# Destination of the elementwise product in the row-maximum reduction, with its scratch tile and dtype constant removed

A Trainium2 kernel in raw Bass, reviewed for correctness before it was run.

## The reference

~~~python
import numpy as np
import jax
import jax.numpy as jnp
def _softmax(x, axis=-1):
    return jax.nn.softmax(x, axis=axis)
def _gelu(x):
    return jax.nn.gelu(x, approximate=True)
def _silu(x):
    return jax.nn.silu(x)
def _sigmoid(x):
    return jax.nn.sigmoid(x)
def _layernorm(x, axis=-1, eps=1e-05):
    m = jnp.mean(x, axis=axis, keepdims=True)
    v = jnp.var(x, axis=axis, keepdims=True)
    return (x - m) / jnp.sqrt(v + eps)
def _scatter_add(tgt, idx, src, axis=0):
    return tgt.at[idx].add(src)
def _segment_sum(src, seg, n):
    return jax.ops.segment_sum(src, seg, n)
kernel_name = 'mk_adj_resnorm_d1_adj_r2_4fe635'
def setup_inputs(seed: int=0):
    np.random.seed(seed)
    _w = jnp.asarray
    def _rec_inputs():
        import jax
        import jax.numpy as jnp
        _gk = jax.random.key(seed)
        x = 7.22e-05 + 1 * jax.random.normal(jax.random.fold_in(_gk, 1), (32, 256, 256), jnp.float32)
        _a = jax.random.bernoulli(jax.random.fold_in(_gk, 2), 0.0625, (32, 256, 256))
        _a = jnp.logical_or(_a, jnp.swapaxes(_a, -1, -2))
        _a = jnp.logical_or(_a, jnp.eye(256, dtype=bool))
        _af = _a.astype(jnp.float32)
        _af = _af * jax.random.uniform(jax.random.fold_in(_gk, 3), (32, 256, 256), jnp.float32, 0.05, 1)
        adj = _af
        return (x, adj)
    x, adj = _rec_inputs()
    def _L0_gnn_setup():
        import jax, jax.numpy as jnp
        import numpy as np
        EMBED_DIM = 256
        NUM_HEADS = 8
        HEAD_DIM = EMBED_DIM // NUM_HEADS
        SCALE = HEAD_DIM ** (-0.5)
        B, S = (16, 512)
        key = jax.random.key(seed)
        ks = jax.random.split(key, 12)
        init = lambda k, shape: jax.random.normal(k, shape, dtype=jnp.float32) * EMBED_DIM ** (-0.5)
        return {'x': jax.random.normal(ks[0], (B, S, EMBED_DIM), dtype=jnp.float32), 'adj_matrix': jax.random.uniform(ks[1], (B, S, S), dtype=jnp.float32), 'bond_matrix': jax.random.uniform(ks[2], (B, S, S), dtype=jnp.float32), 'Wq': init(ks[3], (EMBED_DIM, EMBED_DIM)), 'bq': jnp.zeros((EMBED_DIM,), jnp.float32), 'Wk': init(ks[4], (EMBED_DIM, EMBED_DIM)), 'bk': jnp.zeros((EMBED_DIM,), jnp.float32), 'Wv': init(ks[5], (EMBED_DIM, EMBED_DIM)), 'bv': jnp.zeros((EMBED_DIM,), jnp.float32), 'Wo': init(ks[6], (EMBED_DIM, EMBED_DIM)), 'bo': jnp.zeros((EMBED_DIM,), jnp.float32), 'seq_len': S}
    _L0_gnn_all = _L0_gnn_setup()
    _L0_gnn_in = {k: v for k, v in _L0_gnn_all.items() if k in ('Wq', 'bq', 'Wk', 'bk', 'Wv', 'bv', 'Wo', 'bo')}
    del _L0_gnn_all
    return {'x': x, 'adj': adj, 'L0_gnn_Wq': _L0_gnn_in['Wq'], 'L0_gnn_bq': _L0_gnn_in['bq'], 'L0_gnn_Wk': _L0_gnn_in['Wk'], 'L0_gnn_bk': _L0_gnn_in['bk'], 'L0_gnn_Wv': _L0_gnn_in['Wv'], 'L0_gnn_bv': _L0_gnn_in['bv'], 'L0_gnn_Wo': _L0_gnn_in['Wo'], 'L0_gnn_bo': _L0_gnn_in['bo']}
def reference(x, adj, L0_gnn_Wq, L0_gnn_bq, L0_gnn_Wk, L0_gnn_bk, L0_gnn_Wv, L0_gnn_bv, L0_gnn_Wo, L0_gnn_bo):
    import jax
    import jax.numpy as jnp
    def _L0_gnn_ref(x, adj_matrix, bond_matrix, Wq, bq, Wk, bk, Wv, bv, Wo, bo, seq_len):
        import jax, jax.numpy as jnp
        import numpy as np
        EMBED_DIM = 256
        NUM_HEADS = 8
        HEAD_DIM = EMBED_DIM // NUM_HEADS
        SCALE = HEAD_DIM ** (-0.5)
        B, S = (16, 512)
        b = x.shape[0]
        def proj(W, bias):
            y = jnp.einsum('bse,fe->bsf', x, W) + bias
            return y.reshape(b, seq_len, NUM_HEADS, HEAD_DIM).transpose(0, 2, 1, 3)
        q, k, v = (proj(Wq, bq), proj(Wk, bk), proj(Wv, bv))
        scores = jnp.einsum('bhqd,bhkd->bhqk', q, k) * SCALE
        mask = (adj_matrix + bond_matrix)[:, None, :, :]
        scores = scores * mask
        attn = jax.nn.softmax(scores, axis=-1)
        ctx = jnp.einsum('bhqk,bhkd->bhqd', attn, v)
        ctx = ctx.transpose(0, 2, 1, 3).reshape(b, seq_len, EMBED_DIM)
        return jnp.einsum('bse,fe->bsf', ctx, Wo) + bo
    x = _layernorm(x + _L0_gnn_ref(x, adj, adj, L0_gnn_Wq, L0_gnn_bq, L0_gnn_Wk, L0_gnn_bk, L0_gnn_Wv, L0_gnn_bv, L0_gnn_Wo, L0_gnn_bo, 256), axis=-1)
    return x
_drawn_inputs = setup_inputs
def setup_inputs(seed=0):
    import zlib
    import numpy as np
    out = dict(_drawn_inputs(seed))
    spreads = {'L0_gnn_bq': (0.0, 0.457),
     'L0_gnn_bk': (0.0, 0.57),
     'L0_gnn_bv': (0.0, 0.1),
     'L0_gnn_bo': (0.0, 0.1)}
    factors = {}
    for name, (base, spread) in spreads.items():
        noise = np.random.default_rng([zlib.crc32(name.encode()), seed]).standard_normal(out[name].shape)
        drawn = base * np.exp(spread * noise) if base else spread * noise
        out[name] = jnp.asarray(drawn.astype(out[name].dtype))
    for name, factor in factors.items():
        out[name] = (out[name] * factor).astype(out[name].dtype)
    return out
~~~

## The kernel before

This version failed with a data race:

~~~text
RaceCondition: Single-core race (core 0)
WRITE(unused) without proper synchronization with prior op WRITE(unused) which is DVE instruction #6, but this WRITE is only synchronized with DVE instructions through #5.
Prior Instruction I-2053 : DVE TENSOR_TENSOR_REDUCE_MULT_MAX out=[dt.bfloat16@unused_set:[[512, 128], [1, 256]], dt.float32@top_set:[[32, 128], [1, 1]]] in=[dt.float32@row_bank0_set:[[512, 128], [1, 256]], dt.float32@adj_rows_set:[[2048, 128], [1, 256]], -340282340000000000000000000000000000000, 1] isa_opcode=174 verify=True op_name=TENSOR_TENSOR_REDUCE_MULT_MAX rd1_en=True subdim=0 shape=CustomDveShape.TTSS imm2=0.0 row=1 perf_max=0 stateful=False 
Current Instruction I-2057 : DVE TENSOR_TENSOR_REDUCE_MULT_MAX out=[dt.bfloat16@unused_set:[[512, 128], [1, 256]], dt.float32@top_set+1:[[32, 128], [1, 1]]] in=[dt.float32@row_bank1_set:[[512, 128], [1, 256]], dt.float32@adj_rows_set:[[2048, 128], [1, 256]], -340282340000000000000000000000000000000, 1] isa_opcode=174 verify=True op_name=TENSOR_TENSOR_REDUCE_MULT_MAX rd1_en=True subdim=0 shape=CustomDveShape.TTSS imm2=0.0 row=1 perf_max=0 stateful=False 
~~~

~~~python
from contextlib import ExitStack
import concourse.bass as bass
from concourse import mybir
from concourse.alu_op_type import AluOpType as ALU
ACT = mybir.ActivationFunctionType
F32 = mybir.dt.float32
F32R = mybir.dt.float32r
BF16 = mybir.dt.bfloat16
P = 128
B, S, E = 32, 256, 256
H, D = 8, 32
T = S // P
J = P // D
PAIRS = B // 2
LOW = 64
ROWS = LOW + H
EPS = 1e-5
LOWEST = -3.4028234e38
BODY = 4
FIRST = 3
LOOPS = 6
KQ_SLOTS = {1: 0, 2: 1, 4: 2, 5: 3}
V_SLOTS = {1: 0, 5: 1}
COLUMN_BANKS = 3
BANK_AGE = {0: 2, 1: 2, 2: 5}
def build(nc, x, x_t, adj, adj_t, wq, wk, wv, wo, bq, bk, bv, bo, out):
    ctx = ExitStack()
    with ctx:
        def sb(name, shape, dt=F32):
            return ctx.enter_context(nc.sbuf_tensor(name, shape, dt))
        def bank(name):
            return ctx.enter_context(nc.psum_tensor(name, [P, 512], F32))
        def sem(name):
            return ctx.enter_context(nc.semaphore(name))
        xt = sb("xt", [P, 2, T, 2, S])
        xr = sb("xr", [P, 2, 2, T, E])
        adj_rows = sb("adj_rows", [P, 2, 2, T, S])
        adj_cols = sb("adj_cols", [P, 2, 2, T, S])
        w_q, w_k, w_v, w_o = (sb(f"w_{n}", [P, T, E]) for n in "qkvo")
        b_q, b_k, b_v = (sb(f"b_{n}", [P, T]) for n in "qkv")
        b_o = sb("b_o", [1, E])
        bias = sb("bias", [P, E])
        whole = sb("whole", [P, 2, 512])
        parts = sb("parts", [P, 2, 4, T * 512], F32R)
        stack = sb("stack", [P, 2, 2, J, T * 512], F32R)
        v = sb("v", [P, 2, 2, T, E])
        top = sb("top", [P, 2, T, H])
        cut_top = sb("cut_top", [P, 2, T, ROWS], F32R)
        shift = sb("shift", [ROWS, S], F32R)
        pick = sb("pick", [ROWS, H, P], F32R)
        unused = sb("unused", [P, 2, S], BF16)
        probs = sb("probs", [P, H, T * S])
        folded = sb("folded", [P, H, S])
        inverse = sb("inverse", [P, S])
        context = sb("context", [P, 2, S])
        y = sb("y", [P, T, E])
        stats = sb("stats", [P, T, 6])
        mean_var = sb("mean_var", [P, T, 2])
        scale = sb("scale", [P, 4, T])
        result = sb("result", [P, 2, T, E])
        ident = sb("ident", [P, P])
        ones = sb("ones", [P, P])
        draft = probs[0:ROWS, 0:2, :].rearrange("p a (b k) -> p (a b) k", k=P)
        row_bank = [bank(f"row_bank{n}") for n in range(2)]
        col_bank = [bank(f"col_bank{n}") for n in range(COLUMN_BANKS)]
        ctx_bank = bank("ctx_bank")
        proj_bank = bank("proj_bank")
        out_bank = bank("out_bank")
        weights_in = sem("weights_in")
        xt_in, x_in, adj_in, adj_t_in, stored = (
            [sem(f"{name}{n}") for n in range(2)] for name in ("xt_in", "x_in", "adj_in", "adj_t_in", "stored"))
        stacked = [sem(f"stacked{j}") for j in range(J)]
        cleared, drafted, constants = sem("cleared"), sem("drafted"), sem("constants")
        picked = sem("picked")
        bias_made, bias_ready = sem("bias_made"), sem("bias_ready")
        kq_made, kq_high, kq_low = sem("kq_made"), sem("kq_high"), sem("kq_low")
        v_made, v_ready = sem("v_made"), sem("v_ready")
        rows_made, rows_used = sem("rows_made"), sem("rows_used")
        top_high, top_cut, top_turned, shift_ready = (
            sem("top_high"), sem("top_cut"), sem("top_turned"), sem("shift_ready"))
        cols_made, masked, shifted, probs_ready = (
            sem("cols_made"), sem("masked"), sem("shifted"), sem("probs_ready"))
        folded_ready = sem("folded_ready")
        ctx_made, inverted, ctx_ready = sem("ctx_made"), sem("inverted"), sem("ctx_ready")
        out_made, y_ready, stats_ready, mean_ready = (
            sem("out_made"), sem("y_ready"), sem("stats_ready"), sem("mean_ready"))
        var_added, sd_inverted, scale_ready = sem("var_added"), sem("sd_inverted"), sem("scale_ready")
        passed_dve, passed_pool = sem("passed_dve"), sem("passed_pool")
        x_ready, result_ready = sem("x_ready"), sem("result_ready")
        def flat(tile):
            return tile.rearrange("p a b c -> p (a b c)")
        out_d = out.rearrange("b (t p) e -> b p t e", p=P)
        def wait(eng, what, value):
            if not isinstance(value, int) or value > 0:
                eng.wait_ge(what, value)
        def head(pair, which, o, b):
            j, t = o // T, o % T
            return stack[:, pair % 2, which, j, t * 512 + b * S:t * 512 + (b + 1) * S]
        def stand_apart(eng, passed):
            eng.sem_inc(passed, 1)
        turn = []
        def run_steps(eng, step):
            for g in range(-3, FIRST):
                step(g, g)
            with eng.Fori(0, LOOPS) as u:
                turn.append(u)
                for k in range(FIRST, FIRST + BODY):
                    step(u * BODY + k, k)
            for g in range(FIRST + LOOPS * BODY, B + 2):
                step(g, g)
        def todo(g, k):
            loop = not isinstance(g, int)
            return {
                "rows": loop or 0 <= g + 1 < B,
                "cols": loop or 0 <= g < B,
                "before": loop or 0 <= g - 1 < B,
                "second": loop or 0 <= g - 2 < B,
                "kq": k % 2 == 1 and (loop or (g + 3) // 2 < PAIRS),
                "v": k % 2 == 0 and (loop or (g + 2) // 2 < PAIRS),
            }
        def half(g, k, add):
            return (g + add) // 2 if isinstance(g, int) else turn[-1] * (BODY // 2) + (k + add) // 2
        def nth(pair, kp):
            return pair // 2 if isinstance(pair, int) else turn[-1] + kp // 2
        block = ctx.enter_context(nc.Block())
        @block.sync
        def _(sp):
            for tile, dram in ((w_k, wk), (w_q, wq), (w_v, wv), (w_o, wo)):
                sp.dma_start(tile[:], dram).then_inc(weights_in, 16)
            for tile, dram in ((b_q, bq), (b_k, bk), (b_v, bv), (b_o, bo)):
                sp.dma_start(tile[:], dram).then_inc(weights_in, 16)
            sp.dma_start(flat(xt[:, 0]), x_t[0]).then_inc(xt_in[0], 16)
            def step(g, k):
                if not todo(g, k)["kq"]:
                    return
                pair, kp = half(g, k, 3), (k + 3) // 2
                if not isinstance(g, int) or g + 5 < 2 * PAIRS:
                    wait(sp, v_made, 2 * pair)
                    sp.dma_start(flat(xt[:, (kp + 1) % 2]), x_t[pair + 1]).then_inc(xt_in[(kp + 1) % 2], 16)
                for which in range(2):
                    wait(sp, kq_low, 4 * pair + 2 * which + 2)
                    for j in range(J):
                        wait(sp, cols_made, 8 * g + 2 * j + 2)
                        for group in range(J):
                            part = group % 2 if which == 0 else group // 2
                            sp.dma_start(stack[D * group:D * (group + 1), kp % 2, which, j, :].bitcast(F32),
                                         parts[D * j:D * (j + 1), kp % 2, 2 * which + part, :].bitcast(F32)
                                         ).then_inc(stacked[j], 16)
            run_steps(sp, step)
        @block.tensor
        def _(pe):
            def rows(n, kn, o):
                if o % T == 0:
                    pe.wait_ge(stacked[o // T], half(n, kn, -(kn % 2)) * (8 * 16) + 8 * 16)
                wait(pe, rows_used, 8 * n + o - 1)
                q, key = head(kn // 2, 1, o, kn % 2), head(kn // 2, 0, o, kn % 2)
                for t in range(T):
                    last = nc.tensor.matmul(row_bank[o % 2][:, t * S:(t + 1) * S], q[:, t * P:(t + 1) * P], key,
                                            start=(t == 0), stop=True, skip_group_check=True)
                last.then_inc(rows_made, 1)
            def cols(g, k, o):
                wait(pe, probs_ready, 8 * g + o - BANK_AGE.get(o, COLUMN_BANKS) + 1)
                q, key = head(k // 2, 1, o, k % 2), head(k // 2, 0, o, k % 2)
                for t in range(T):
                    last = nc.tensor.matmul(col_bank[o % COLUMN_BANKS][:, t * S:(t + 1) * S],
                                            key[:, t * P:(t + 1) * P], q,
                                            start=(t == 0), stop=True, skip_group_check=True)
                last.then_inc(cols_made, 1)
            def subtract_top(g, o):
                if o == 0:
                    pe.wait_ge(shift_ready, g + 1)
                pe.wait_ge(masked, 8 * g + o + 1)
                nc.tensor.matmul(col_bank[o % COLUMN_BANKS][:], pick[:, o, :],
                                 shift[:].unsqueeze(1).to_broadcast([ROWS, T, S]),
                                 start=False, stop=True, skip_group_check=True).then_inc(shifted, 1)
            def turn_top(g, k):
                pe.wait_ge(top_cut, g + 1)
                wait(pe, y_ready, g - 1)
                for t in range(T):
                    last = nc.tensor.transpose(out_bank[0:ROWS, t * P:(t + 1) * P],
                                               cut_top[:, k % 2, t, :].bitcast(F32), ident[:])
                last.then_inc(top_turned, 1)
            def project_kq(pair, kp, c):
                w = w_k if c < 2 else w_q
                if c == 0:
                    pe.wait_ge(xt_in[kp % 2], nth(pair, kp) * 16 + 16)
                    wait(pe, v_ready, 2 * pair)
                else:
                    pe.wait_ge(kq_high, 4 * pair + c)
                for t in range(T):
                    last = nc.tensor.matmul(proj_bank[:], w[:, t, (c % 2) * P:(c % 2 + 1) * P],
                                            xt[:, kp % 2, t].rearrange("p b s -> p (b s)"),
                                            start=(t == 0), stop=(t == T - 1))
                last.then_inc(kq_made, 1)
            def project_v(pair, kp, b):
                if b == 0:
                    pe.wait_ge(kq_high, 4 * pair + 4)
                else:
                    pe.wait_ge(v_ready, 2 * pair + 1)
                for n in range(T):
                    for t in range(T):
                        last = nc.tensor.matmul(proj_bank[:, n * E:(n + 1) * E],
                                                xt[:, kp % 2, t, b, n * P:(n + 1) * P], w_v[:, t, :],
                                                start=(n == 0 and t == 0), stop=(t == T - 1),
                                                skip_group_check=True)
                last.then_inc(v_made, 1)
            def weigh_v(g, k, half_):
                if half_ == 0:
                    pe.wait_ge(v_ready, g + 1)
                wait(pe, ctx_ready, 2 * g + half_)
                pe.wait_ge(folded_ready, 4 * g + 2 * half_ + 2)
                heads = range(J * half_, J * half_ + J)
                for t in range(T):
                    for o in heads:
                        c = D * (o % J)
                        nc.tensor.matmul(ctx_bank[c:c + D, 0:S], v[:, (k // 2) % 2, k % 2, t, o * D:(o + 1) * D],
                                         probs[:, o, t * S:(t + 1) * S], start=(t == 0), stop=(t == T - 1),
                                         tile_position=(0, c))
                for o in heads:
                    c = D * (o % J)
                    last = nc.tensor.matmul(ctx_bank[c:c + D, S:2 * S], ones[:, 0:D], folded[:, o, :],
                                            start=True, stop=True, tile_position=(0, c))
                last.then_inc(ctx_made, 1)
            def project_out(g):
                pe.wait_ge(ctx_ready, 2 * g + 2)
                if isinstance(g, int) and g + 1 == B:
                    pe.wait_ge(y_ready, g)
                else:
                    pe.wait_ge(shift_ready, g + 2)
                for n in range(T):
                    for f in range(T):
                        last = nc.tensor.matmul(out_bank[:, n * E:(n + 1) * E], context[:, f, n * P:(n + 1) * P],
                                                w_o[:, f, :], start=(n == 0 and f == 0), stop=(f == T - 1),
                                                skip_group_check=True)
                last.then_inc(out_made, 1)
            pe.wait_ge(constants, 1)
            pe.wait_ge(weights_in, 8 * 16)
            nc.tensor.matmul(out_bank[:, 0:E], ones[0:1, :], b_o[:], start=True, stop=False)
            for f in range(T):
                last = nc.tensor.matmul(out_bank[:, 0:E], b_v[:, f:f + 1].to_broadcast([P, P]), w_o[:, f, :],
                                        start=False, stop=(f == T - 1))
            last.then_inc(bias_made, 1)
            pe.wait_ge(bias_ready, 1)
            pe.wait_ge(picked, 1)
            def step(g, k):
                do = todo(g, k)
                for o in range(H):
                    if do["rows"]:
                        rows(g + 1, k + 1, o)
                    if do["cols"]:
                        cols(g, k, o)
                    if o == 0:
                        if do["before"]:
                            subtract_top(g - 1, H - 1)
                        if do["cols"]:
                            turn_top(g, k)
                    elif do["cols"]:
                        subtract_top(g, o - 1)
                    if do["kq"] and o in KQ_SLOTS:
                        project_kq(half(g, k, 3), (k + 3) // 2, KQ_SLOTS[o])
                    if do["v"] and o in V_SLOTS:
                        project_v(half(g, k, 2), (k + 2) // 2, V_SLOTS[o])
                    if o == 3 and do["before"]:
                        weigh_v(g - 1, k - 1, 1)
                    if o == 6 and do["before"]:
                        project_out(g - 1)
                    if o == 7 and do["cols"]:
                        weigh_v(g, k, 0)
            run_steps(pe, step)
        @block.vector
        def _(dve):
            def reduce_rows(n, kn, o):
                if o == 0:
                    dve.wait_ge(adj_in[(kn // 2) % 2], nth(half(n, kn, -(kn % 2)), kn // 2) * 16 + 16)
                dve.wait_ge(rows_made, 8 * n + o + 1)
                stand_apart(dve, passed_dve)
                for t in range(T):
                    last = nc.vector.tensor_tensor_reduce(
                        unused[:, t, :], row_bank[o % 2][:, t * S:(t + 1) * S],
                        adj_rows[:, (kn // 2) % 2, kn % 2, t, :], 1.0, LOWEST, ALU.mult, ALU.max,
                        top[:, kn % 2, t, o:o + 1])
                last.then_inc(rows_used, 1)
            def cut_tops(n, kn):
                dve.wait_ge(rows_used, 8 * n + 8)
                high, low = cut_top[:, kn % 2, :, 0:H], cut_top[:, kn % 2, :, LOW:ROWS]
                nc.vector.tensor_scalar(high, top[:, kn % 2], -1.0, None, ALU.mult).then_inc(top_high, 1)
                dve.wait_ge(top_high, n + 1)
                nc.vector.scalar_tensor_tensor(low, top[:, kn % 2], -1.0, high.bitcast(F32),
                                               ALU.mult, ALU.subtract).then_inc(top_cut, 1)
            def mask_cols(g, k, o):
                if o == 0:
                    dve.wait_ge(adj_t_in[(k // 2) % 2], nth(half(g, k, -(k % 2)), k // 2) * 16 + 16)
                dve.wait_ge(cols_made, 8 * g + o + 1)
                tile = col_bank[o % COLUMN_BANKS][:]
                nc.vector.tensor_tensor(tile, tile, adj_cols[:, (k // 2) % 2, k % 2].rearrange("p t s -> p (t s)"),
                                        ALU.mult).then_inc(masked, 1)
            def invert(g, half_):
                dve.wait_ge(ctx_made, 2 * g + half_ + 1)
                nc.vector.reciprocal(inverse[:], ctx_bank[:, S:2 * S]).then_inc(inverted, 1)
            def scale_context(g, half_):
                dve.wait_ge(inverted, 2 * g + half_ + 1)
                wait(dve, out_made, g)
                nc.vector.tensor_tensor(context[:, half_, :], ctx_bank[:, 0:S], inverse[:],
                                        ALU.mult).then_inc(ctx_ready, 1)
            def add_residual(g, k):
                dve.wait_ge(out_made, g + 1)
                dve.wait_ge(x_ready, g + 1)
                wait(dve, result_ready, g)
                nc.vector.tensor_tensor(y[:].rearrange("p t e -> p (t e)"), out_bank[:],
                                        xr[:, (k // 2) % 2, k % 2].rearrange("p t e -> p (t e)"),
                                        ALU.add).then_inc(y_ready, 1)
            def row_stats(g):
                dve.wait_ge(y_ready, g + 1)
                for t in range(T):
                    last = nc.vector.bn_stats(stats[:, t, :], y[:, t, :])
                last.then_inc(stats_ready, 1)
            def aggregate(g):
                dve.wait_ge(stats_ready, g + 1)
                wait(dve, scale_ready, g)
                stand_apart(dve, passed_dve)
                for t in range(T):
                    last = nc.vector.bn_aggr(mean_var[:, t, :], stats[:, t, :])
                last.then_inc(mean_ready, 1)
            nc.vector.memset(cut_top[:].bitcast(F32), 0.0)
            nc.vector.memset(scale[:, 1, :], -0.5)
            nc.vector.memset(ones[:], 1.0).then_inc(cleared, 1)
            dve.wait_ge(cleared, 1)
            dve.wait_ge(drafted, 3)
            nc.vector.tensor_copy(pick[:], draft).then_inc(picked, 1)
            dve.wait_ge(bias_made, 1)
            nc.vector.tensor_copy(bias[:], out_bank[:, 0:E]).then_inc(bias_ready, 1)
            def step(g, k):
                do = todo(g, k)
                for o in range(H):
                    if do["rows"]:
                        reduce_rows(g + 1, k + 1, o)
                        if o == H - 1:
                            cut_tops(g + 1, k + 1)
                    if do["cols"]:
                        mask_cols(g, k, o)
                    if do["before"]:
                        if o == 0:
                            invert(g - 1, 0)
                        if o == 1:
                            scale_context(g - 1, 0)
                        if o == 4:
                            invert(g - 1, 1)
                        if o == 5:
                            scale_context(g - 1, 1)
                        if o == 7:
                            add_residual(g - 1, k - 1)
                    if do["second"]:
                        if o == 0:
                            row_stats(g - 2)
                        if o == 1:
                            aggregate(g - 2)
            run_steps(dve, step)
        @block.scalar
        def _(act):
            def load_masks(pair, kp):
                wait(act, masked, 16 * (pair - 1))
                act.dma_start(flat(adj_rows[:, kp % 2]), adj[pair]).then_inc(adj_in[kp % 2], 16)
                act.dma_start(flat(adj_cols[:, kp % 2]), adj_t[pair]).then_inc(adj_t_in[kp % 2], 16)
            def load_x(pair, kp):
                wait(act, y_ready, 2 * (pair - 1))
                act.dma_start(flat(xr[:, kp % 2]), x[pair]).then_inc(x_in[kp % 2], 16)
            def exp(g, k, o):
                act.wait_ge(shifted, 8 * g + o + 1)
                if o % J == 0:
                    wait(act, ctx_made, 2 * g - 1 + o // J)
                nc.scalar.activation(probs[:, o, :], col_bank[o % COLUMN_BANKS][:], ACT.Exp,
                                     scale=2.0 * float(D) ** -0.5).then_inc(probs_ready, 1)
            def copy_shift(g):
                act.wait_ge(top_turned, g + 1)
                nc.scalar.copy(shift[:], out_bank[0:ROWS, 0:S]).then_inc(shift_ready, 1)
            def cut_kq(pair, kp, c):
                act.wait_ge(kq_made, 4 * pair + c + 1)
                wait(act, kq_low, 4 * pair + c - 1)
                b = (b_k if c < 2 else b_q)[:, c % 2:c % 2 + 1]
                nc.scalar.activation(whole[:, c % 2, :], proj_bank[:], ACT.Identity, bias=b)
                nc.scalar.activation(parts[:, kp % 2, 2 * (c // 2), (c % 2) * 512:(c % 2 + 1) * 512],
                                     proj_bank[:], ACT.Identity, bias=b).then_inc(kq_high, 1)
            def copy_v(pair, kp, b):
                act.wait_ge(v_made, 2 * pair + b + 1)
                nc.scalar.copy(v[:, kp % 2, b].rearrange("p t e -> p (t e)"), proj_bank[:]).then_inc(v_ready, 1)
            def normalise(g, k):
                act.wait_ge(scale_ready, g + 1)
                wait(act, stored[k % 2], half(g, k, -(k % 2)) * 16)
                for t in range(T):
                    last = nc.scalar.activation(result[:, k % 2, t, :], y[:, t, :], ACT.Identity,
                                                bias=scale[:, 3, t:t + 1], scale=scale[:, 2, t:t + 1])
                last.then_inc(result_ready, 1)
            def store(g, k):
                act.wait_ge(result_ready, g + 1)
                act.dma_start(out_d[g], result[:, k % 2]).then_inc(stored[k % 2], 16)
            act.wait_ge(weights_in, 8 * 16)
            act.wait_ge(picked, 1)
            def step(g, k):
                do = todo(g, k)
                for o in range(H):
                    if o == 0:
                        if do["before"]:
                            exp(g - 1, k - 1, H - 1)
                        if do["cols"]:
                            copy_shift(g)
                        if do["v"]:
                            load_masks(half(g, k, 2), (k + 2) // 2)
                        if k % 2 == 1 and do["rows"]:
                            load_x(half(g, k, 1), (k + 1) // 2)
                    elif do["cols"]:
                        exp(g, k, o - 1)
                    if do["kq"] and o in KQ_SLOTS:
                        cut_kq(half(g, k, 3), (k + 3) // 2, KQ_SLOTS[o])
                    if do["v"] and o in V_SLOTS:
                        copy_v(half(g, k, 2), (k + 2) // 2, V_SLOTS[o])
                    if do["second"]:
                        if o == 4:
                            normalise(g - 2, k - 2)
                        if o == 5:
                            store(g - 2, k - 2)
            run_steps(act, step)
            for n in range(2):
                act.wait_ge(stored[n], 16 * (B // 2))
        @block.gpsimd
        def _(pool):
            def low_kq(pair, kp, c):
                pool.wait_ge(kq_high, 4 * pair + c + 1)
                cut = slice((c % 2) * 512, (c % 2 + 1) * 512)
                nc.gpsimd.tensor_tensor(parts[:, kp % 2, 2 * (c // 2) + 1, cut], whole[:, c % 2, :],
                                        parts[:, kp % 2, 2 * (c // 2), cut].bitcast(F32),
                                        ALU.subtract).then_inc(kq_low, 1)
            def fold(g, i):
                pool.wait_ge(probs_ready, 8 * g + 2 * i + 2)
                wait(pool, ctx_made, 2 * g - 1 + i // 2)
                nc.gpsimd.tensor_tensor(folded[:, 2 * i:2 * i + 2, :], probs[:, 2 * i:2 * i + 2, 0:S],
                                        probs[:, 2 * i:2 * i + 2, S:2 * S], ALU.add).then_inc(folded_ready, 1)
            def add_bias(pair, kp, b):
                if b == 0:
                    pool.wait_ge(x_in[kp % 2], nth(pair, kp) * 16 + 16)
                tile = xr[:, kp % 2, b]
                nc.gpsimd.tensor_tensor(tile, tile, bias[:].unsqueeze(1).to_broadcast([P, T, E]),
                                        ALU.add).then_inc(x_ready, 1)
            def make_scale(g):
                pool.wait_ge(mean_ready, g + 1)
                wait(pool, result_ready, g)
                stand_apart(pool, passed_pool)
                nc.gpsimd.tensor_scalar(scale[:, 0, :], mean_var[:, :, 1], EPS, 1.0, ALU.add,
                                        ALU.mult).then_inc(var_added, 1)
                pool.wait_ge(var_added, g + 1)
                nc.gpsimd.tensor_tensor(scale[:, 2, :], scale[:, 0, :], scale[:, 1, :],
                                        ALU.pow).then_inc(sd_inverted, 1)
                pool.wait_ge(sd_inverted, 2 * g + 1)
                nc.gpsimd.tensor_tensor(scale[:, 3, :], mean_var[:, :, 0], scale[:, 2, :],
                                        ALU.mult).then_inc(sd_inverted, 1)
                pool.wait_ge(sd_inverted, 2 * g + 2)
                stand_apart(pool, passed_pool)
                nc.gpsimd.tensor_scalar(scale[:, 3, :], scale[:, 3, :], -1.0, 0.0, ALU.mult,
                                        ALU.add).then_inc(scale_ready, 1)
            nc.gpsimd.memset(ident[:], 0.0)
            nc.gpsimd.memset(draft, 0.0).then_inc(drafted, 1)
            pool.wait_ge(drafted, 1)
            nc.gpsimd.affine_select(out=ident[:], in_=ident[:], compare_op=ALU.not_equal, fill=1.0, base=0,
                                    pattern=[[-1, P]], channel_multiplier=1)
            nc.gpsimd.affine_select(out=draft, in_=draft, compare_op=ALU.not_equal, fill=1.0, base=0,
                                    pattern=[[-1, H], [0, P]], channel_multiplier=1).then_inc(drafted, 1)
            pool.wait_ge(drafted, 2)
            nc.gpsimd.affine_select(out=draft, in_=draft, compare_op=ALU.not_equal, fill=1.0, base=-LOW,
                                    pattern=[[-1, H], [0, P]], channel_multiplier=1).then_inc(drafted, 1)
            pool.wait_ge(cleared, 1)
            pool.wait_ge(drafted, 3)
            pool.memset(folded[:, 0, 0:1], 0.0).then_inc(constants, 1)
            pool.wait_ge(bias_ready, 1)
            def step(g, k):
                do = todo(g, k)
                for o in range(H):
                    if do["before"] and o == 1:
                        fold(g - 1, 3)
                    if do["cols"] and o in (3, 5, 7):
                        fold(g, (o - 3) // 2)
                    if do["kq"] and o in KQ_SLOTS:
                        low_kq(half(g, k, 3), (k + 3) // 2, KQ_SLOTS[o])
                    if do["second"] and o == 2:
                        make_scale(g - 2)
                    if do["cols"] and k % 2 == 0 and o in (4, 6):
                        add_bias(half(g, k, 0), k // 2, (o - 4) // 2)
            run_steps(pool, step)
def kernel(x, adj, L0_gnn_Wq, L0_gnn_bq, L0_gnn_Wk, L0_gnn_bk, L0_gnn_Wv, L0_gnn_bv, L0_gnn_Wo, L0_gnn_bo):
    import numpy as np
    import concourse.bacc as bacc
    from concourse.bass_utils import run_bass_kernel_spmd
    def rows_in(w):
        return np.ascontiguousarray(w.transpose().reshape(T, P, -1).transpose(1, 0, 2))
    def by_tile(w):
        return w.reshape(J, T, D, -1).transpose(1, 0, 2, 3).reshape(w.shape)
    def pairs(a, order):
        a = a.reshape(PAIRS, 2, T, P, -1).transpose((0, 3, 1, 2, 4) if order == "b t" else (0, 3, 2, 1, 4))
        return np.ascontiguousarray(a.reshape(PAIRS, P, -1))
    x, adj = np.asarray(x), np.asarray(adj)
    wq, wk, wv, wo = (np.asarray(w) for w in (L0_gnn_Wq, L0_gnn_Wk, L0_gnn_Wv, L0_gnn_Wo))
    bq, bk, bv, bo = (np.asarray(b) for b in (L0_gnn_bq, L0_gnn_bk, L0_gnn_bv, L0_gnn_bo))
    data = {
        "x": pairs(x, "b t"),
        "x_t": pairs(x.transpose(0, 2, 1), "t b"),
        "adj": pairs(adj, "b t"),
        "adj_t": pairs(adj.transpose(0, 2, 1), "b t"),
        "wq": rows_in(by_tile(wq)),
        "wk": rows_in(by_tile(wk)),
        "wv": rows_in(wv),
        "wo": rows_in(wo),
        "bq": np.ascontiguousarray(by_tile(bq).reshape(T, P).transpose()),
        "bk": np.ascontiguousarray(by_tile(bk).reshape(T, P).transpose()),
        "bv": np.ascontiguousarray(bv.reshape(T, P).transpose()),
        "bo": bo.reshape(1, E),
    }
    nc = bacc.Bacc("TRN2", target_bir_lowering=False, num_devices=1)
    args = [nc.dram_tensor(f"in_{n}", a.shape, F32, kind="ExternalInput").ap() for n, a in data.items()]
    out = nc.dram_tensor("out", (B, S, E), F32, kind="ExternalOutput").ap()
    build(nc, *args, out)
    r = run_bass_kernel_spmd(nc, [{f"in_{n}": a for n, a in data.items()}], core_ids=[0])
    return r.results[0]["out"]
~~~

## The change

The row pass needs only the per-query maximum of score times mask, so the elementwise product of the fused multiply-and-max is thrown away. It used to go to one bf16 SBUF tile shared by every head, where consecutive heads overwrote each other with nothing ordering the writes. The product now goes back over the score half it was read from. The semaphores that already hand `row_bank` between the TensorEngine and the VectorEngine then cover the discarded write too.

~~~diff
--- before.py
+++ after.py
@@ -4,9 +4,8 @@
 from concourse.alu_op_type import AluOpType as ALU
 ACT = mybir.ActivationFunctionType
 F32 = mybir.dt.float32
 F32R = mybir.dt.float32r
-BF16 = mybir.dt.bfloat16
 P = 128
 B, S, E = 32, 256, 256
 H, D = 8, 32
 T = S // P
@@ -47,9 +46,8 @@
         top = sb("top", [P, 2, T, H])
         cut_top = sb("cut_top", [P, 2, T, ROWS], F32R)
         shift = sb("shift", [ROWS, S], F32R)
         pick = sb("pick", [ROWS, H, P], F32R)
-        unused = sb("unused", [P, 2, S], BF16)
         probs = sb("probs", [P, H, T * S])
         folded = sb("folded", [P, H, S])
         inverse = sb("inverse", [P, S])
         context = sb("context", [P, 2, S])
@@ -274,11 +272,11 @@
                     dve.wait_ge(adj_in[(kn // 2) % 2], nth(half(n, kn, -(kn % 2)), kn // 2) * 16 + 16)
                 dve.wait_ge(rows_made, 8 * n + o + 1)
                 stand_apart(dve, passed_dve)
                 for t in range(T):
+                    tile = row_bank[o % 2][:, t * S:(t + 1) * S]
                     last = nc.vector.tensor_tensor_reduce(
-                        unused[:, t, :], row_bank[o % 2][:, t * S:(t + 1) * S],
-                        adj_rows[:, (kn // 2) % 2, kn % 2, t, :], 1.0, LOWEST, ALU.mult, ALU.max,
+                        tile, tile, adj_rows[:, (kn // 2) % 2, kn % 2, t, :], 1.0, LOWEST, ALU.mult, ALU.max,
                         top[:, kn % 2, t, o:o + 1])
                 last.then_inc(rows_used, 1)
             def cut_tops(n, kn):
                 dve.wait_ge(rows_used, 8 * n + 8)
~~~

## The check

The check is the build for the chip, then a run in the instruction-level simulator with its race detector on. The run must end, and the outputs must be finite and agree with the reference within bounds. The ways it can end:

A. it passes
B. a data race: two accesses to the same memory (SBUF, PSUM or DRAM) that nothing orders, a PSUM bank conflict among them
C. a semaphore race: a wait that different increments can meet, or an increment or clear that is not ordered with a wait and can change what the wait sees
D. deadlock or hang: instructions wait on each other for ever, whether the build finds the cycle, the simulator stops, or the run times out
E. NaN or inf turns up in an output or on the way
F. wrong values: finite, but they differ from the reference by more than the check allows
G. a read of memory that was never written or still holds another tile's data, or an access out of bounds
H. the build refuses the kernel: no space, an operand or instruction that the hardware rules do not allow, or a check of the builder such as low-precision accumulation
I. the chip stops the program with an error

## The review, before the run

**The changed write.** `reduce_rows(n, o)` now reads and writes `row_bank[o % 2]`.
- The matmuls that fill the bank end in `rows_made`, and the VectorEngine waits `8 * n + o + 1`.
- The next matmul into that bank belongs to head o+2. It waits `rows_used` at `8 * n + o - 1` in its own numbering, which is exactly the completion of head o.
- Across batches, head 0 waits 8n-1 (head 6 of n-1) and head 1 waits 8n (head 7 of n-1).
- Only the first fill of each bank skips the wait, and nothing has written those banks before.
- So two VectorEngine writes to one half-bank are always joined by `rows_used`, a matmul and `rows_made`. The old failure between heads 0 and 1 is gone, because they now write different banks.
- The t=0 and t=1 instructions touch disjoint 256-column halves. The increment sits on the second and covers both.

**Operand rules.** The output is fp32, and one of the two tensor inputs is in PSUM. Both fit the Trainium skill's "PSUM — Partial Sum Buffer" page. Input and output have the same access pattern, as in `mask_cols`.

**Written bits.** The first row matmul uses `start=(t == 0)` and clears the whole bank's bits. The second half then overwrites, so product data left behind cannot leak into later scores. `subtract_top` accumulates onto masked data in `col_bank`, where both halves' bits were set by `cols`.

**`top`, `cut_top`, `shift`.**
- `cut_tops` waits all eight `rows_used`, then `top_high`.
- Reuse two batches later passes through `top_cut`, `turn_top` and later `rows_made`.
- `copy_shift(g)` follows `turn_top(g)`, which follows `subtract_top(g - 1, H - 1)` on the TensorEngine.

**Other banks.**
- `col_bank` ages 2, 2, 5 and otherwise 3 match the heads' o mod 3 assignment.
- `out_bank` alternates through `y_ready`, `shift_ready` and `out_made`; the last batch takes the `y_ready` branch.
- `ctx_bank` goes through `ctx_ready`, and `proj_bank` through `kq_high` and `v_ready`.
- Eight banks are used in all.

**Same-engine rewrites.**
- `inverse` is ordered via `ctx_made`.
- `stats` is ordered via the later `y_ready`.
- `mean_var` is ordered via `scale_ready`.
- `whole` is ordered via `kq_low` at c-1.
- `probs` and `folded` are ordered via `ctx_made`.

No second tile like `unused` was found.

**Loop arithmetic.** The loop covers g = 3 to 26, and its guards hold there: kq reaches pair 14 and rows reach batch 27. BODY = 4 preserves both parities.

**Deadlock.** The chain `subtract_top(g-1,7)`, `exp`, `fold(g-1,3)`, `weigh_v(g-1,1)`, `scale_context`, `project_out`, `add_residual` runs forward in every engine's order.

**Space.** About 190 KiB per partition remain in use, less than before.

**Numerics.**
- The product is no longer rounded to bf16 on output. The maximum was already a separate fp32 result.
- Softmax uses 2·adj through `scale=2.0 * float(D) ** -0.5`.
- The value bias is folded exactly, because attention rows sum to one.

**Least trusted place: `stacked[j]` in the prologue.**
- In steady state, pair p's copies wait `cols_made` at 8g+2j+2. By then the TensorEngine has already waited `stacked[j]` for pair p-1.
- At g = -1 that value is -6, -4, -2 or 0, so `wait` drops it.
- Pair 1's first copies need only `kq_low` >= 6. That follows `rows(0, 2)`, which has waited `stacked[0]` and `stacked[1]` but not `stacked[2]` or `stacked[3]`.
- Pair 1's increments on those two are therefore not ordered after the waits for 128.
- The Trainium skill's "DMA: Bandwidth & Descriptors" page warns about two transfers sharing a semaphore in flight.
- All sixteen increments per pair-0/pair-1 `stacked[j]` come from one queue, issued pair 0 first. `stacked[2]` is waited on well before the activation, subtraction and copy for pair 1 could finish.
- A detector that takes one queue's increments in order accepts this; a stricter one would not.
- The change does not touch this path.

The edited buffer is closed by existing waits, and everything else traced is ordered. The remaining risk is mainly that prologue semaphore.

Chances: A 0.74, B 0.06, C 0.09, D 0.02, E 0.01, F 0.03, G 0.01, H 0.03, I 0.01.

Forecast: A.

## The result

The version failed with a semaphore race.

~~~text
SemaphoreRace: SP (I-107) increments semaphore 113:stacked2 from 128 to 144 and is not ordered after PE (I-422)'s wait for it >= 128, which can be met by SP (I-88) (incremented it to 80), SP (I-89) (incremented it to 96), SP (I-90) (incremented it to 112), SP (I-91) (incremented it to 128) and also by SP (I-89) (incremented it to 96), SP (I-90) (incremented it to 112), SP (I-91) (incremented it to 128) and this update: on hardware the wait may pass after either.
~~~

## The repair

A later version passed the same check. Against the failing version:

~~~diff
--- before.py
+++ after.py
@@ -67,7 +67,7 @@
         weights_in = sem("weights_in")
         xt_in, x_in, adj_in, adj_t_in, stored = (
             [sem(f"{name}{n}") for n in range(2)] for name in ("xt_in", "x_in", "adj_in", "adj_t_in", "stored"))
-        stacked = [sem(f"stacked{j}") for j in range(J)]
+        stacked = [[sem(f"stacked{n}_{j}") for j in range(J)] for n in range(2)]
         cleared, drafted, constants = sem("cleared"), sem("drafted"), sem("constants")
         picked = sem("picked")
         bias_made, bias_ready = sem("bias_made"), sem("bias_ready")
@@ -143,13 +143,13 @@
                             part = group % 2 if which == 0 else group // 2
                             sp.dma_start(stack[D * group:D * (group + 1), kp % 2, which, j, :].bitcast(F32),
                                          parts[D * j:D * (j + 1), kp % 2, 2 * which + part, :].bitcast(F32)
-                                         ).then_inc(stacked[j], 16)
+                                         ).then_inc(stacked[kp % 2][j], 16)
             run_steps(sp, step)
         @block.tensor
         def _(pe):
             def rows(n, kn, o):
                 if o % T == 0:
-                    pe.wait_ge(stacked[o // T], half(n, kn, -(kn % 2)) * (8 * 16) + 8 * 16)
+                    pe.wait_ge(stacked[(kn // 2) % 2][o // T], nth(half(n, kn, -(kn % 2)), kn // 2) * (8 * 16) + 8 * 16)
                 wait(pe, rows_used, 8 * n + o - 1)
                 q, key = head(kn // 2, 1, o, kn % 2), head(kn // 2, 0, o, kn % 2)
                 for t in range(T):
~~~

## Why

**The lines at fault.** One semaphore per j serves every pair: `stacked = [sem(f"stacked{j}") for j in range(J)]`. Each pair adds 2 × 4 × 16 = 128 to it through `.then_inc(stacked[j], 16)`. The TensorEngine waits for a running total, which is 128 for pair 0. That wait proves pair 0 complete only if no increment of pair 1 can arrive before it while a pair 0 copy is still outstanding.

**What SP waits for before pair 1's copies.** Pair 1 is issued at step g = -1.
- `wait(sp, v_made, 2 * pair)` concerns pair 0's value projections, done a step earlier.
- `wait(sp, cols_made, 8 * g + 2 * j + 2)` gives -6, -4, -2 and 0 for j = 0 to 3. For an integer the helper emits a wait only when `value > 0`, so all four vanish.
- `wait(sp, kq_low, 4 * pair + 2 * which + 2)` gives 6 for `which` = 0. The `v_made` wait is met earlier in the TensorEngine's order, so this is the gate that counts.

**What that gate proves.** `kq_low` 6 needs `project_kq` with c = 1, placed by `KQ_SLOTS` at o = 2. In the TensorEngine's step g = -1, `rows(0, ...)` waits on `stacked[0]` at o = 0 and on `stacked[1]` at o = 2, before that projection. It waits on `stacked[2]` at o = 4 and on `stacked[3]` at o = 6, both later. So pair 1's increments of `stacked[0]` and `stacked[1]` follow the first waits for 128, and the first four on `stacked[2]`, those of `which` = 0, do not.

**The message.** I-88 to I-91 bring stacked2 from 64 to 128: pair 0, `which` = 1, j = 2. If each SP instruction takes one number, I-92 to I-95 are j = 3. I-96 is the `v_made` wait, I-97 the next `x_t` load and I-98 the `kq_low` wait. I-99 to I-106 are pair 1's j = 0 and j = 1, and I-107 is its first copy for j = 2. This count leaves no room for a `cols_made` wait. The tool's second combination drops I-88's 16 and uses I-107's instead, so the wait for 128 could pass with a pair 0 copy still outstanding.

**Relation to the change.** The change touches none of these lines. It removed the race on `unused`, at which the previous run had stopped.

**The repair.** It has three edits, all about this fault.
- Two sets of semaphores, `stacked{n}_{j}`, are declared.
- The copies increment `stacked[kp % 2][j]`, so pair 1 no longer adds to pair 0's semaphore.
- The wait uses `stacked[(kn // 2) % 2][o // T]` and counts with `nth(...)`, one 128 for every second pair.

The next user of pair 0's semaphores is pair 2, at g = 1. Its `cols_made` wait is 10 + 2j, which follows `cols(1, 2j + 1)` on the TensorEngine and so every wait for pair 0. This is a cure: the wait can now be met only by the copies it stands for.

**What stays open.** `stacked[3]` has the same gap by the same arithmetic, but no message shows it. `rows(1, ...)` waits for 128 again one step later, also unordered with pair 1's copies. Whether the detector would object to that repeat, which follows an earlier wait of the same engine for the same value, is not shown. The wait in the message is taken to be the one at head 4 of batch 0; I-422 was not counted out.

## On a chip

It could do harm: the Trainium skill's "DMA: Bandwidth & Descriptors" page says that a DMA's engines post their increments independently, and that with two transfers in flight on one semaphore the later one's early increments can fill the count for the earlier. The TensorEngine could then read a part of `stack` that a slow engine has not yet written. That needs an engine lagging behind by the copies between I-91 and I-107, so it should be rare; nothing was run on a chip.

## The review in hindsight

The review found the right place, the dropped waits and the reason `stacked[2]` and `stacked[3]` differ from the other two. It named the cause but chose A and gave C 0.09.

Two steps turned it away. "`stacked[2]` is waited on well before the activation, subtraction and copy for pair 1 could finish" puts expected timing in place of an ordering edge. If the TensorEngine is held at that very wait by a slow copy, ScalarE, GPSIMD and SP can still go on and issue pair 1's copy.

"A detector that takes one queue's increments in order accepts this" let the forecast lean on one queue finishing in order, although the same sentence allowed that a stricter detector would object. The page it cites two lines earlier denies that order: each copy is split over up to 16 engines. With 32 partitions per copy the page's rule gives 16, so one engine can have posted nine times while another has posted seven, and the sum is still 128.

"The change does not touch this path" carried no weight either, because the earlier run had ended at a different fault and so cleared nothing after it.

## What to carry to other kernels

When several DMAs in flight add to one semaphore, look for the line that orders each later increment after the wait for the earlier total, or after all the increments which that total counts; a shared issuing queue is not such a line. Evaluate every wait in the prologue with real numbers, since a wait for zero or below, which the helper here drops, gives none of the ordering that holds in the steady loop. One semaphore per buffer slot, as in this repair, takes the other slot's transfers off the wait; check then that the slot's own next transfers are ordered after every wait for the earlier total, or after all the increments which that total counts. After a fix to one reported race, review the untouched code as well, because a run that stopped at its first fault has not cleared the rest.
